# A change to a kernel

A Trainium2 kernel in Tile. Each change is traced through the code before it is run; then its result is given, and at the end why.

## The inputs

From the reference program:

~~~python
kernel_name = 'mk_adj_resnorm_d2_adj_512_871908'
def setup_inputs(seed: int = 0):
    np.random.seed(seed)
    _w = jnp.asarray
    def _rec_inputs():
        import jax
        import jax.numpy as jnp
        _gk = jax.random.key(seed)
        x = -0.001547 + 1.001 * jax.random.normal(jax.random.fold_in(_gk, 1), (128, 128, 512), jnp.float32)
        _a = jax.random.bernoulli(jax.random.fold_in(_gk, 2), 0.0625, (128, 128))
        _a = jnp.logical_or(_a, jnp.swapaxes(_a, -1, -2))
        _a = jnp.logical_or(_a, jnp.eye(128, dtype=bool))
        _af = _a.astype(jnp.float32)
        _af = _af * jax.random.uniform(jax.random.fold_in(_gk, 3), (128, 128), jnp.float32, 0.05, 0.237401)
        adj = _af
        return x, adj
    x, adj = _rec_inputs()
    def _L0_gnn_setup():
        import jax, jax.numpy as jnp
        import numpy as np
        key = jax.random.key(seed)
        k1, k2, k3, k4 = jax.random.split(key, 4)
        B, D, N = (4, 128, 512)
        scale = 1.0 / np.sqrt(2 * D)
        x = jax.random.normal(k1, (B, D, N), dtype=jnp.float32)
        W1 = jax.random.normal(k2, (D, D), dtype=jnp.float32) * scale
        W2 = jax.random.normal(k3, (D, D), dtype=jnp.float32) * scale
        b = jax.random.normal(k4, (D,), dtype=jnp.float32) * scale
        return {'x': x, 'W1': W1, 'W2': W2, 'b': b}
    _L0_gnn_all = _L0_gnn_setup()
    _L0_gnn_in = {k: v for k, v in _L0_gnn_all.items() if k in ('b', )}
    del _L0_gnn_all
    def _L1_gnn_setup():
        import jax, jax.numpy as jnp
        import numpy as np
        B, N, D, H = (16, 1025, 512, 8)
        LN_EPS = 1e-05
        def _make_mask(key, n):
            n_proto = n - 1
            adj = jax.random.bernoulli(key, 0.03, (n_proto, n_proto)).astype(jnp.float32)
            adj = jnp.clip(adj + adj.T + jnp.eye(n_proto, dtype=jnp.float32), 0.0, 1.0)
            mask = jnp.zeros((n, n), dtype=jnp.float32)
            mask = mask.at[0, :].set(1.0).at[:, 0].set(1.0)
            mask = mask.at[1:, 1:].set(adj)
            return mask
        key = jax.random.key(seed)
        ks = jax.random.split(key, 7)
        s = 1.0 / np.sqrt(D)
        return {'x': jax.random.normal(ks[0], (B, N, D), dtype=jnp.float32), 'w_qkv': jax.random.uniform(ks[1], (D, 3 * D), dtype=jnp.float32, minval=-s, maxval=s), 'w_proj': jax.random.uniform(ks[2], (D, D), dtype=jnp.float32, minval=-s, maxval=s), 'b_proj': jnp.zeros((D,), dtype=jnp.float32), 'ln_gamma': jnp.ones((D,), dtype=jnp.float32), 'ln_beta': jnp.zeros((D,), dtype=jnp.float32), 'attn_mask': _make_mask(ks[3], N)}
    _L1_gnn_all = _L1_gnn_setup()
    _L1_gnn_in = {k: v for k, v in _L1_gnn_all.items() if k in ('w_qkv', 'w_proj', 'b_proj', 'ln_gamma', 'ln_beta', )}
    del _L1_gnn_all
    return {
        "x": x,
        "adj": adj,
        "L0_gnn_b": _L0_gnn_in["b"],
        "L1_gnn_w_qkv": _L1_gnn_in["w_qkv"],
        "L1_gnn_w_proj": _L1_gnn_in["w_proj"],
        "L1_gnn_b_proj": _L1_gnn_in["b_proj"],
        "L1_gnn_ln_gamma": _L1_gnn_in["ln_gamma"],
        "L1_gnn_ln_beta": _L1_gnn_in["ln_beta"],
    }
~~~

## The kernel

This version passes the check below.

~~~python
from contextlib import ExitStack
import concourse.bass as bass
import concourse.tile as tile
from concourse import mybir
from concourse.masks import make_identity
from concourse._compat import with_exitstack
FP = mybir.dt.float32
AF = mybir.ActivationFunctionType
ALU = mybir.AluOpType
AX = mybir.AxisListType
H = 8
EPS = 1e-5
MASKED = -1e30
ORDER = ("p1", "p7", "p5", "p6", "p2", "p4", "p3")
B11, T1, B21, B22, T2, T3, T4 = range(7)
RIGHT = {"p1": B11, "p2": B21, "p3": B22, "p4": T4, "p5": T1, "p6": T2, "p7": T3}
BANK = {"p1": "a", "p2": "a", "p7": "c", "p4": "c", "p5": "d", "p3": "d", "p6": "b"}
@with_exitstack
def tile_adj_resnorm_d2(
    ctx: ExitStack,
    tc: tile.TileContext,
    x: bass.AP,
    adj: bass.AP,
    b0: bass.AP,
    w_qkv: bass.AP,
    w_proj: bass.AP,
    b_proj: bass.AP,
    ln_gamma: bass.AP,
    ln_beta: bass.AP,
    out: bass.AP,
):
    nc = tc.nc
    B, T, D = x.shape
    P = 128
    G = 4
    assert T == P and D == 512 and B % G == 0
    NG = B // G
    KC = D // P
    HD = D // H
    HP = H // 2
    scale = HD ** -0.5
    HT = 2 * P
    const = ctx.enter_context(tc.tile_pool(name="const", bufs=1))
    xpool = ctx.enter_context(tc.tile_pool(name="xpool", bufs=17))
    half = ctx.enter_context(tc.tile_pool(name="half", bufs=3))
    work = ctx.enter_context(tc.tile_pool(name="work", bufs=1))
    small = ctx.enter_context(tc.tile_pool(name="small", bufs=6))
    ps_b = ctx.enter_context(tc.tile_pool(name="ps_b", bufs=1, space=bass.MemoryType.PSUM))
    ps_2 = ctx.enter_context(tc.tile_pool(name="ps_2", bufs=1, space=bass.MemoryType.PSUM))
    ps_1 = ctx.enter_context(tc.tile_pool(name="ps_1", bufs=2, space=bass.MemoryType.PSUM))
    xt = {}
    def load_x(b):
        xt[b] = xpool.tile([P, D], FP, tag="xt", name=f"xt_{b}")
        nc.sync.dma_start(xt[b], x[b])
    adj_sb = const.tile([P, P], FP, name="adj_sb")
    b0_sb = const.tile([P, 1], FP, name="b0_sb")
    ident = const.tile([P, P], FP, name="ident")
    make_identity(nc, ident)
    mhalf = const.tile([P, 1], FP, name="mhalf")
    nc.vector.memset(mhalf, -0.5)
    W = {}
    def load_w(name, src):
        w = const.tile([P, 7, 2, HT], FP, name=f"w_{name}")
        W[name] = w
        s = src.rearrange("(h c p) (d f) -> h p d c f", p=P, c=2, d=2)
        for h in range(2):
            for d in range(2):
                nc.sync.dma_start(w[:, 2 * h + d], s[h, :, d])
    def weight_sums(name, engines, first=0):
        w = W[name]
        todo = [(T3, B22, T1), (T1, T1, B11), (T2, B22, T1), (T4, B21, T2)]
        for e, (o, i0, i1) in zip(engines, todo[first:]):
            e.tensor_tensor(w[:, o], w[:, i0], w[:, i1], op=ALU.subtract)
    def load_row(vec, name):
        t = const.tile([P, D], FP, name=name)
        nc.sync.dma_start(t, bass.AP(tensor=vec.tensor, offset=vec.offset, ap=[[0, P], [1, D]]))
        return t
    wsrc = {n: w_qkv[:, i * D : (i + 1) * D] for i, n in enumerate(("q", "k", "v"))}
    wsrc["o"] = w_proj
    nc.sync.dma_start(adj_sb, adj)
    load_x(0)
    load_x(1)
    nc.sync.dma_start(b0_sb, b0.rearrange("(p o) -> p o", o=1))
    load_x(2)
    load_x(3)
    load_w("q", wsrc["q"])
    load_w("k", wsrc["k"])
    load_x(4)
    beta_sb = load_row(ln_beta, "beta_sb")
    load_x(5)
    load_w("v", wsrc["v"])
    load_x(6)
    load_x(7)
    load_w("o", wsrc["o"])
    bproj_sb = load_row(b_proj, "bproj_sb")
    gamma_sb = load_row(ln_gamma, "gamma_sb")
    warm_ps = ps_1.tile([P, P], FP, tag="ps1", name="warm_ps")
    for _ in range(16):
        nc.tensor.transpose(warm_ps, ident, ident)
    adjT_ps = ps_1.tile([P, P], FP, tag="ps1", name="adjT_ps")
    nc.tensor.transpose(adjT_ps, adj_sb, ident)
    adjT = const.tile([P, P], FP, name="adjT")
    nc.scalar.copy(adjT, adjT_ps)
    mask = const.tile([P, P], FP, name="mask")
    mask_b = mask[:, None, :].to_broadcast([P, H, P])
    def stats(src, name):
        st = small.tile([P, 6], FP, tag="bnst", name=f"st_{name}")
        nc.vector.bn_stats(st, src)
        mv = small.tile([P, 2], FP, tag="mv", name=f"mv_{name}", bufs=8)
        nc.vector.bn_aggr(mv, st)
        return mv
    def rstd_of(mv, name):
        r = small.tile([P, 1], FP, tag="rstd", name=f"rstd_{name}", bufs=8)
        nc.gpsimd.tensor_scalar(r, mv[:, 1:2], EPS, None, op0=ALU.add)
        nc.gpsimd.tensor_tensor(r, r, mhalf, op=ALU.pow)
        return r
    norm0 = {}
    pa0 = {}
    def layer0_conv(b, ps=None):
        pa0[b] = ps_1.tile([P, D], FP, tag="ps1", name=f"pa_{b}") if ps is None else ps
        nc.tensor.matmul(pa0[b], adjT, xt[b], start=True, stop=True)
    def layer0_stats(b):
        mv = stats(xt[b], f"0_{b}")
        norm0[b] = mv, rstd_of(mv, f"0_{b}")
    def layer0_shift(b, eng=None):
        eng = eng or nc.gpsimd
        mv, rstd = norm0[b]
        r = small.tile([P, 1], FP, tag="r", name=f"r_{b}")
        nc.vector.tensor_reduce(r, pa0.pop(b), AX.X, ALU.max)
        eng.tensor_scalar(r, r, b0_sb, 0.0, op0=ALU.add, op1=ALU.max)
        m = small.tile([P, 1], FP, tag="m", name=f"m_{b}")
        eng.tensor_tensor(m, mv[:, 0:1], r, op=ALU.add)
        sh = small.tile([P, 1], FP, tag="sh", name=f"sh_{b}")
        eng.tensor_scalar(sh, r, m, rstd, op0=ALU.subtract, op1=ALU.mult)
        norm0[b] = rstd, sh
    def layer0_norm(b):
        rstd, sh = norm0.pop(b)
        nc.scalar.activation(xt[b], xt[b], AF.Identity, bias=sh, scale=rstd)
    xT = {}
    def transpose_x(b):
        h, j = b // 2, b % 2
        if h not in xT:
            xT[h] = half.tile([P, KC, HT], FP, tag="xT", name=f"xT_{h}")
        pt = ps_1.tile([P, KC, P], FP, tag="ps1", name=f"ptx_{b}")
        for c in range(KC):
            nc.tensor.transpose(pt[:, c, :], xt[b][:, c * P : (c + 1) * P], ident)
        nc.scalar.copy(xT[h][:, :, j * P : (j + 1) * P], pt)
    def add_beta(b):
        nc.gpsimd.tensor_tensor(xt[b], xt[b], beta_sb, op=ALU.add)
    lefts = {}
    def left_blocks(key, h0, h1):
        lefts[key] = {"p1": h0[:, 0:2, :], "p2": h0[:, 2:4, :], "a21": h1[:, 0:2, :], "p4": h1[:, 2:4, :]}
    def left_sums(key):
        s = lefts[key]
        def make(p, tag, i0, i1, op, bufs=1):
            s[p] = work.tile([P, 2, HT], FP, tag=tag, name=f"{tag}_{key[0]}{key[1]}", bufs=bufs)
            nc.vector.tensor_tensor(s[p], s[i0], s[i1], op=op)
        make("p7", "s3", "p1", "a21", ALU.subtract)
        make("p5", "s1", "a21", "p4", ALU.add)
        make("p6", "s2", "p5", "p1", ALU.subtract)
        make("p3", "s4", "p2", "p6", ALU.subtract, bufs=2)
    class Block:
        def __init__(self, name, w, left, transposed, dst):
            self.name, self.w, self.left, self.transposed = name, W[w], left, transposed
            self.dst = dst
            self.bank, self.t = {}, {}
        def tmp(self, n):
            self.t[n] = work.tile([P, 2, HT], FP, tag=f"b{n}", name=f"b{n}_{self.name}")
            return self.t[n]
        def multiply(self, p):
            bank, first = BANK[p], BANK[p] not in self.bank
            if first:
                self.bank[bank] = ps_b.tile([P, 2, HT], FP, tag=f"bank_{bank}", name=f"ps{bank}_{self.name}")
            ps, a, w = self.bank[bank], self.left[p], self.w[:, RIGHT[p]]
            for c in range(2):
                cs = slice(c * P, (c + 1) * P)
                for kc in range(2):
                    lhsT, rhs = (w[:, kc, cs], a[:, kc, :]) if self.transposed else (a[:, kc, cs], w[:, kc, :])
                    nc.tensor.matmul(
                        ps[:, c, :], lhsT, rhs, start=(first and c == 0 and kc == 0),
                        stop=(c == 1 and kc == 1), skip_group_check=True,
                    )
        def step(self, p):
            self.multiply(p)
            bank, t = self.bank, self.t
            add = lambda o, i0, i1: nc.vector.tensor_tensor(o, i0, i1, op=ALU.add)
            if p == "p1":
                nc.scalar.copy(self.tmp("t1"), bank["a"])
            elif p == "p7":
                nc.scalar.copy(self.tmp("t7"), bank["c"])
            elif p == "p5":
                add(self.tmp("t57"), bank["d"], t["t7"])
            elif p == "p6":
                add(self.tmp("u2"), bank["b"], t["t1"])
                add(self.dst(1, 1), t["t57"], t["u2"])
            elif p == "p2":
                nc.scalar.copy(self.dst(0, 0), bank["a"])
            elif p == "p4":
                add(self.dst(1, 0), bank["c"], t["u2"])
            elif p == "p3":
                add(self.dst(0, 1), bank["d"], t["u2"])
    qT, kT, vv, oT, oo = {}, {}, {}, {}, {}
    def qk_block(name, store, g):
        for h in (2 * g, 2 * g + 1):
            store[h] = half.tile([P, KC, HT], FP, tag="qkv", name=f"{name}T_{h}", bufs=8)
        dst = lambda t, d: store[2 * g + t][:, 2 * d : 2 * d + 2, :]
        return Block(f"{name}{g}", name, lefts["x", g], True, dst)
    def row_block(name, w, store, left, g, tag, bufs):
        for h in (2 * g, 2 * g + 1):
            store[h] = half.tile([P, 2, D], FP, tag=tag, name=f"{name}_{h}", bufs=bufs)
        dst = lambda t, d: store[2 * g + t][:, :, d * HT : (d + 1) * HT]
        return Block(f"{name}{g}", w, left, False, dst)
    E = {}
    def scores(b):
        h, j = b // 2, b % 2
        ts = slice(j * P, (j + 1) * P)
        psc = ps_2.tile([P, 2, HP, P], FP, tag="ps2", name=f"psc_{b}")
        for hp in range(HP):
            for s in range(2):
                rs = slice(s * HD, (s + 1) * HD)
                nc.tensor.matmul(psc[:, s, hp, :], qT[h][rs, hp, ts], kT[h][rs, hp, ts], start=True, stop=True)
        e = work.tile([P, H, P], FP, tag="e", name=f"e_{b}", bufs=2)
        nc.vector.scalar_tensor_tensor(
            e, psc.rearrange("p s a m -> p (s a) m"), scale, mask_b, op0=ALU.mult, op1=ALU.add,
        )
        nmax = small.tile([P, H], FP, tag="nmax", name=f"nmax_{b}", bufs=2)
        nc.vector.tensor_reduce(nmax, e, AX.X, ALU.max, negate=True)
        E[b] = e, nmax
    def exps(b):
        e, nmax = E[b]
        sums = small.tile([P, H], FP, tag="sums", name=f"sums_{b}", bufs=2)
        for j in range(H):
            nc.scalar.activation(
                e[:, j, :], e[:, j, :], AF.Exp, bias=nmax[:, j : j + 1], accum_out=sums[:, j : j + 1],
            )
        E[b] = e, sums
    def normalize(b):
        e, sums = E[b]
        rsum = small.tile([P, H], FP, tag="rsum", name=f"rsum_{b}", bufs=2)
        nc.vector.reciprocal(rsum, sums)
        nc.vector.tensor_tensor(e, e, rsum[:, :, None].to_broadcast([P, H, P]), op=ALU.mult)
    eT = {}
    def transpose_e(b):
        e, _ = E.pop(b)
        ppt = ps_2.tile([P, H, P], FP, tag="ps2", name=f"ppt_{b}")
        for j in range(H):
            nc.tensor.transpose(ppt[:, j, :], e[:, j, :], ident)
        eT[b] = work.tile([P, H, P], FP, tag="eT", name=f"eT_{b}")
        nc.scalar.copy(eT[b], ppt)
    def attend(b):
        h, j = b // 2, b % 2
        if j == 0:
            oT[h] = half.tile([P, KC, HT], FP, tag="oT", name=f"oT_{h}")
        et = eT.pop(b)
        pav = ps_1.tile([P, HP, P], FP, tag="ps1", name=f"pav_{b}")
        for hp in range(HP):
            for s in range(2):
                hd = 2 * hp + s
                nc.tensor.matmul(
                    pav[s * HD : (s + 1) * HD, hp, :], vv[h][:, j, hd * HD : (hd + 1) * HD],
                    et[:, s * HP + hp, :], start=True, stop=True,
                )
        nc.scalar.copy(oT[h][:, :, j * P : (j + 1) * P], pav)
    F = {}
    def end1(b):
        o = oo[b // 2][:, b % 2, :]
        nc.vector.tensor_tensor(o, o, bproj_sb, op=ALU.add)
        mv = stats(o, f"1_{b}")
        F[b] = mv, rstd_of(mv, f"1_{b}")
    def end2(b):
        o = oo[b // 2][:, b % 2, :]
        mv, rstd = F[b]
        t = work.tile([P, D], FP, tag="t", name=f"t_{b}", bufs=2)
        nc.vector.scalar_tensor_tensor(t, o, mv[:, 0:1], gamma_sb, op0=ALU.subtract, op1=ALU.mult)
        nc.vector.scalar_tensor_tensor(t, t, rstd, o, op0=ALU.mult, op1=ALU.add)
        y = xt[b]
        nc.vector.tensor_tensor(y, t, y, op=ALU.add)
        mv2 = stats(y, f"2_{b}")
        rstd2 = rstd_of(mv2, f"2_{b}")
        sh = small.tile([P, 1], FP, tag="sh2", name=f"sh2_{b}")
        nc.gpsimd.tensor_scalar(sh, mv2[:, 0:1], rstd2, -1.0, op0=ALU.mult, op1=ALU.mult)
        F[b] = rstd2, sh
    def end3(b):
        rstd2, sh = F.pop(b)
        y = xt.pop(b)
        nc.scalar.activation(y, y, AF.Identity, bias=sh, scale=rstd2)
        nc.sync.dma_start(out[b], y)
    wo = W["o"]
    def plain_o(b):
        raise NotImplementedError
    events = []
    def at(i, k, f, *a):
        events.append(((i, k), len(events), f, a))
    def x_sums(g):
        left_blocks(("x", g), xT[2 * g], xT[2 * g + 1])
        left_sums(("x", g))
    def o_sums(g):
        left_blocks(("o", g), oT[2 * g], oT[2 * g + 1])
        left_sums(("o", g))
    def block_at(slot, make, order=ORDER):
        box = []
        at(slot, -0.5, lambda: box.append(make()))
        for k, p in enumerate(order):
            at(slot, k, lambda p=p: box[0].step(p))
    for b in range(B):
        g, j = b // G, b % G
        at(b, 1.1, scores, b)
        at(b, 2.1, exps, b)
        at(b, 5.1, normalize, b)
        at(b + 1, 3.1, transpose_e, b)
        at(b + 1, 5.2, attend, b)
        if g >= 1:
            early = b == G
            pre = G * (g - 2) + 2 + j
            if b >= 2 * G:
                at(pre - 2, 6.1, load_x, b)
            at(pre - 1 + early, 2.2, layer0_conv, b)
            at(pre - 1 + early, 2.3, layer0_stats, b)
            at(pre - 1 + early, 2.4, layer0_shift, b)
            at(pre, 0.1 + 3 * early, layer0_norm, b)
            at(pre, 4.1, transpose_x, b)
            at(pre, 5.3, add_beta, b)
        post = G * (g + 1) + 2 + j
        at(post, 0.2, end1, b)
        at(post, 3.2, end2, b)
        at(post, 6.2, end3, b)
    for g in range(NG):
        if g >= 1:
            at(G * (g - 1) + 1, 6.3, x_sums, g)
        order = ORDER if g else ("p1", "p2", "p7", "p5", "p6", "p4", "p3")
        block_at(G * (g - 1) + 2, lambda g=g: qk_block("q", qT, g), order)
        block_at(G * (g - 1) + 3, lambda g=g: qk_block("k", kT, g))
        block_at(G * g, lambda g=g: row_block("v", "v", vv, lefts["x", g], g, "qkv", 8))
        at(G * (g + 1), 6.3, o_sums, g)
        block_at(G * (g + 1) + 1, lambda g=g: row_block("o", "o", oo, lefts["o", g], g, "o", 3))
    V, GP = nc.vector, nc.gpsimd
    for b, bank in enumerate("abcd"):
        layer0_conv(b, ps_b.tile([P, D], FP, tag=f"bank_{bank}", name=f"pa_{b}"))
    layer0_stats(0)
    layer0_stats(1)
    weight_sums("q", [GP, GP])
    layer0_shift(0, V)
    layer0_norm(0)
    transpose_x(0)
    layer0_stats(2)
    layer0_shift(1, V)
    layer0_norm(1)
    transpose_x(1)
    layer0_stats(3)
    layer0_shift(2, V)
    layer0_norm(2)
    layer0_shift(3, V)
    layer0_norm(3)
    weight_sums("q", [V, V], 2)
    V.tensor_scalar(mask, adj_sb, 0.0, MASKED, op0=ALU.is_equal, op1=ALU.mult)
    xT[1] = half.tile([P, KC, HT], FP, tag="xT", name="xT_1")
    left_blocks(("x", 0), xT[0], xT[1])
    at(-2, -0.3, transpose_x, 2)
    at(-2, 0.1, transpose_x, 3)
    at(-2, 0.2, left_sums, ("x", 0))
    at(-2, 3.3, lambda: [add_beta(b) for b in range(G)])
    at(-2, 3.5, weight_sums, "k", [GP, GP, GP, GP])
    at(-1, 3.5, weight_sums, "v", [GP, GP, GP, GP])
    at(0, 4.5, weight_sums, "o", [GP, GP, GP, GP])
    for _, _, f, a in sorted(events, key=lambda e: e[:2]):
        f(*a)
    last = {}
    for i in list(nc.cur_bb.bb.instructions):
        if i.engine in last:
            tc.add_manual_dep(
                i, last[i.engine],
                mybir.DependencyInfo(mybir.DependencyClass.NoSync, mybir.DependencyReason.DATA),
                reason="order",
            )
        last[i.engine] = i.name
_INS = [
    "x", "adj", "L0_gnn_b", "L1_gnn_w_qkv", "L1_gnn_w_proj", "L1_gnn_b_proj",
    "L1_gnn_ln_gamma", "L1_gnn_ln_beta",
]
def kernel(**inputs):
    import numpy as _np
    import concourse.bacc as _bacc
    import concourse.tile as _tile
    from concourse.bass_utils import run_bass_kernel_spmd as _run
    nc = _bacc.Bacc("TRN2", target_bir_lowering=False, num_devices=1)
    arrays, args = {}, []
    for name in _INS:
        a = _np.ascontiguousarray(inputs[name])
        arrays[f"in_{name}_dram"] = a
        args.append(nc.dram_tensor(f"in_{name}_dram", a.shape, mybir.dt.from_np(a.dtype), kind="ExternalInput").ap())
    args.append(nc.dram_tensor("out_dram", inputs["x"].shape, FP, kind="ExternalOutput").ap())
    with _tile.TileContext(nc) as tc:
        tile_adj_resnorm_d2(tc, *args)
    r = _run(nc, [arrays], core_ids=[0])
    return r.results[0]["out_dram"]
~~~

## The check

Each version is built for the chip and then run in the instruction-level simulator with its race detector on. The run must end, and the outputs must be finite and agree with the reference within bounds. A version can fail by a data race, a semaphore race, a deadlock, NaN or inf, wrong values, a read of memory that it has not written, or a refusal by the build. The simulator fills memory that was never written with NaN and refuses most reads of bytes that still belong to an earlier tile. Tile gives a tile its slot at its first write; tiles of one tag take their slots in the order in which the code first writes them, while other ready work may be reordered; a deadlock over slots is found when the kernel is built.

## Change 1, to the kernel above

~~~diff
--- before.py
+++ after.py
@@ -12,7 +12,8 @@
 EPS = 1e-5
 MASKED = -1e30
 ORDER = ("p1", "p7", "p5", "p6", "p2", "p4", "p3")
-B11, T1, B21, B22, T2, T3, T4 = range(7)
+B11, T1, B21, B22, T2, T3, T4, KEPT = range(8)
+B12 = {"q": T1, "k": T1, "v": T1, "o": KEPT}
 RIGHT = {"p1": B11, "p2": B21, "p3": B22, "p4": T4, "p5": T1, "p6": T2, "p7": T3}
 BANK = {"p1": "a", "p2": "a", "p7": "c", "p4": "c", "p5": "d", "p3": "d", "p6": "b"}
 @with_exitstack
@@ -60,15 +61,15 @@
     nc.vector.memset(mhalf, -0.5)
     W = {}
     def load_w(name, src):
-        w = const.tile([P, 7, 2, HT], FP, name=f"w_{name}")
+        w = const.tile([P, 8 if name == "o" else 7, 2, HT], FP, name=f"w_{name}")
         W[name] = w
         s = src.rearrange("(h c p) (d f) -> h p d c f", p=P, c=2, d=2)
         for h in range(2):
             for d in range(2):
-                nc.sync.dma_start(w[:, 2 * h + d], s[h, :, d])
+                nc.sync.dma_start(w[:, B12[name] if (h, d) == (0, 1) else 2 * h + d], s[h, :, d])
     def weight_sums(name, engines, first=0):
-        w = W[name]
-        todo = [(T3, B22, T1), (T1, T1, B11), (T2, B22, T1), (T4, B21, T2)]
+        w, b12 = W[name], B12[name]
+        todo = [(T3, B22, b12), (T1, b12, B11), (T2, B22, T1), (T4, B21, T2)]
         for e, (o, i0, i1) in zip(engines, todo[first:]):
             e.tensor_tensor(w[:, o], w[:, i0], w[:, i1], op=ALU.subtract)
     def load_row(vec, name):
@@ -81,22 +82,17 @@
     load_x(0)
     load_x(1)
     nc.sync.dma_start(b0_sb, b0.rearrange("(p o) -> p o", o=1))
-    load_x(2)
-    load_x(3)
+    for b in range(2, G + 2):
+        load_x(b)
     load_w("q", wsrc["q"])
     load_w("k", wsrc["k"])
-    load_x(4)
     beta_sb = load_row(ln_beta, "beta_sb")
-    load_x(5)
     load_w("v", wsrc["v"])
-    load_x(6)
-    load_x(7)
+    load_x(G + 2)
+    load_x(G + 3)
     load_w("o", wsrc["o"])
     bproj_sb = load_row(b_proj, "bproj_sb")
     gamma_sb = load_row(ln_gamma, "gamma_sb")
-    warm_ps = ps_1.tile([P, P], FP, tag="ps1", name="warm_ps")
-    for _ in range(16):
-        nc.tensor.transpose(warm_ps, ident, ident)
     adjT_ps = ps_1.tile([P, P], FP, tag="ps1", name="adjT_ps")
     nc.tensor.transpose(adjT_ps, adj_sb, ident)
     adjT = const.tile([P, P], FP, name="adjT")
@@ -261,20 +257,20 @@
                     et[:, s * HP + hp, :], start=True, stop=True,
                 )
         nc.scalar.copy(oT[h][:, :, j * P : (j + 1) * P], pav)
-    F = {}
+    F, PO = {}, {}
     def end1(b):
         o = oo[b // 2][:, b % 2, :]
-        nc.vector.tensor_tensor(o, o, bproj_sb, op=ALU.add)
+        nc.vector.tensor_tensor(o, PO.pop(b, o), bproj_sb, op=ALU.add)
         mv = stats(o, f"1_{b}")
         F[b] = mv, rstd_of(mv, f"1_{b}")
     def end2(b):
         o = oo[b // 2][:, b % 2, :]
         mv, rstd = F[b]
         t = work.tile([P, D], FP, tag="t", name=f"t_{b}", bufs=2)
+        y = xt[b]
         nc.vector.scalar_tensor_tensor(t, o, mv[:, 0:1], gamma_sb, op0=ALU.subtract, op1=ALU.mult)
-        nc.vector.scalar_tensor_tensor(t, t, rstd, o, op0=ALU.mult, op1=ALU.add)
-        y = xt[b]
-        nc.vector.tensor_tensor(y, t, y, op=ALU.add)
+        (nc.gpsimd if b >= B - 2 * G else nc.vector).tensor_tensor(y, o, y, op=ALU.add)
+        nc.vector.scalar_tensor_tensor(y, t, rstd, y, op0=ALU.mult, op1=ALU.add)
         mv2 = stats(y, f"2_{b}")
         rstd2 = rstd_of(mv2, f"2_{b}")
         sh = small.tile([P, 1], FP, tag="sh2", name=f"sh2_{b}")
@@ -285,9 +281,19 @@
         y = xt.pop(b)
         nc.scalar.activation(y, y, AF.Identity, bias=sh, scale=rstd2)
         nc.sync.dma_start(out[b], y)
-    wo = W["o"]
     def plain_o(b):
-        raise NotImplementedError
+        h, j = b // 2, b % 2
+        if h not in oo:
+            oo[h] = half.tile([P, 2, D], FP, tag="o", name=f"o_{h}")
+        po = ps_1.tile([P, D], FP, tag="ps1", name=f"po_{b}")
+        for d in range(2):
+            for kc in range(KC):
+                w = W["o"][:, ((B11, KEPT), (B21, B22))[kc // 2][d], kc % 2]
+                nc.tensor.matmul(
+                    po[:, d * HT : (d + 1) * HT], oT[h][:, kc, j * P : (j + 1) * P], w,
+                    start=(d == 0 and kc == 0), stop=(d == 1 and kc == KC - 1), skip_group_check=True,
+                )
+        PO[b] = po
     events = []
     def at(i, k, f, *a):
         events.append(((i, k), len(events), f, a))
@@ -297,67 +303,105 @@
     def o_sums(g):
         left_blocks(("o", g), oT[2 * g], oT[2 * g + 1])
         left_sums(("o", g))
-    def block_at(slot, make, order=ORDER):
+    def block_at(make, places):
         box = []
-        at(slot, -0.5, lambda: box.append(make()))
-        for k, p in enumerate(order):
-            at(slot, k, lambda p=p: box[0].step(p))
+        at(places[0][0], places[0][1] - 0.5, lambda: box.append(make()))
+        for i, k, p in places:
+            at(i, k, lambda p=p: box[0].step(p))
+    in_slot = lambda i, order=ORDER: [(i, k, p) for k, p in enumerate(order)]
+    first_tail = B - G
     for b in range(B):
         g, j = b // G, b % G
-        at(b, 1.1, scores, b)
-        at(b, 2.1, exps, b)
-        at(b, 5.1, normalize, b)
-        at(b + 1, 3.1, transpose_e, b)
-        at(b + 1, 5.2, attend, b)
+        if b < first_tail:
+            at(b, 1.1, scores, b)
+            at(b, 2.1, exps, b)
+            at(b, 5.1, normalize, b)
+        if b + 1 < first_tail:
+            at(b + 1, 3.1, transpose_e, b)
+            at(b + 1, 5.2, attend, b)
+        elif b + 1 == first_tail:
+            at(b, 5.6, transpose_e, b)
+            at(b, 6.6, attend, b)
         if g >= 1:
-            early = b == G
             pre = G * (g - 2) + 2 + j
             if b >= 2 * G:
                 at(pre - 2, 6.1, load_x, b)
-            at(pre - 1 + early, 2.2, layer0_conv, b)
+            if b >= G + 2:
+                at(pre - 1, 2.2, layer0_conv, b)
+            early = b == G
             at(pre - 1 + early, 2.3, layer0_stats, b)
             at(pre - 1 + early, 2.4, layer0_shift, b)
             at(pre, 0.1 + 3 * early, layer0_norm, b)
             at(pre, 4.1, transpose_x, b)
             at(pre, 5.3, add_beta, b)
         post = G * (g + 1) + 2 + j
-        at(post, 0.2, end1, b)
-        at(post, 3.2, end2, b)
-        at(post, 6.2, end3, b)
+        if g < NG - 3:
+            at(post, 0.2, end1, b)
+            at(post, 3.2, end2, b)
+            at(post, 6.2, end3, b)
+        elif g == NG - 3:
+            post = G * (g + 1) + 2 + j // 2
+            at(post, 0.2 + j % 2 * 3, end1, b)
+            at(post, 2.2 + j % 2 * 3, end2, b)
+            at(post, 4.2 + j % 2 * 2, end3, b)
+    v_block = lambda g: row_block("v", "v", vv, lefts["x", g], g, "qkv", 8)
+    o_block = lambda g: row_block("o", "o", oo, lefts["o", g], g, "o", 3)
     for g in range(NG):
         if g >= 1:
             at(G * (g - 1) + 1, 6.3, x_sums, g)
         order = ORDER if g else ("p1", "p2", "p7", "p5", "p6", "p4", "p3")
-        block_at(G * (g - 1) + 2, lambda g=g: qk_block("q", qT, g), order)
-        block_at(G * (g - 1) + 3, lambda g=g: qk_block("k", kT, g))
-        block_at(G * g, lambda g=g: row_block("v", "v", vv, lefts["x", g], g, "qkv", 8))
-        at(G * (g + 1), 6.3, o_sums, g)
-        block_at(G * (g + 1) + 1, lambda g=g: row_block("o", "o", oo, lefts["o", g], g, "o", 3))
+        block_at(lambda g=g: qk_block("q", qT, g), in_slot(G * (g - 1) + 2, order))
+        block_at(lambda g=g: qk_block("k", kT, g), in_slot(G * (g - 1) + 3))
+        places = in_slot(G * g)
+        if g == 0:
+            places = [(i // 7, i % 7, p) for i, p in zip((0, 2, 4, 6, 7, 9, 11), ORDER)]
+        if g < NG - 1:
+            block_at(lambda g=g: v_block(g), places)
+        if g < NG - 2:
+            at(G * (g + 1), 6.3, o_sums, g)
+            block_at(lambda g=g: o_block(g), in_slot(G * (g + 1) + 1))
+    def tail():
+        a, b, c, d = range(B - 4, B)
+        s, t, u, w = range(B - 8, B - 4)
+        o_sums(NG - 2)
+        o = o_block(NG - 2)
+        o.step("p1"); o.step("p7"); scores(a); exps(a); o.step("p5"); o.step("p6"); normalize(a)
+        scores(b); exps(b); o.step("p2"); o.step("p4"); transpose_e(a); normalize(b); o.step("p3")
+        v = v_block(NG - 1)
+        v.step("p1"); end1(s); v.step("p7"); end2(s); v.step("p5"); end1(t); v.step("p6"); end3(s)
+        v.step("p2"); end2(t); v.step("p4"); end1(u); v.step("p3"); end3(t)
+        scores(c); exps(c); attend(a); end2(u); transpose_e(b); plain_o(a); end1(w); end3(u)
+        attend(b); end2(w); normalize(c); scores(d); exps(d); plain_o(b); end1(a); end3(w)
+        transpose_e(c); end2(a); end1(b); normalize(d); end3(a); attend(c); end2(b)
+        plain_o(c); end3(b); transpose_e(d); end1(c); attend(d); end2(c); plain_o(d); end3(c)
+        end1(d); end2(d); end3(d)
+    at(first_tail, 0, tail)
     V, GP = nc.vector, nc.gpsimd
     for b, bank in enumerate("abcd"):
         layer0_conv(b, ps_b.tile([P, D], FP, tag=f"bank_{bank}", name=f"pa_{b}"))
-    layer0_stats(0)
-    layer0_stats(1)
-    weight_sums("q", [GP, GP])
+    start_ps = ps_2.tile([P, 2, D], FP, tag="ps2", name="start_ps")
+    for b in range(3):
+        layer0_stats(b)
     layer0_shift(0, V)
     layer0_norm(0)
     transpose_x(0)
-    layer0_stats(2)
+    layer0_conv(G, start_ps[:, 0])
     layer0_shift(1, V)
     layer0_norm(1)
     transpose_x(1)
+    layer0_conv(G + 1, start_ps[:, 1])
     layer0_stats(3)
     layer0_shift(2, V)
     layer0_norm(2)
     layer0_shift(3, V)
     layer0_norm(3)
-    weight_sums("q", [V, V], 2)
+    weight_sums("q", [GP, GP, V, V])
     V.tensor_scalar(mask, adj_sb, 0.0, MASKED, op0=ALU.is_equal, op1=ALU.mult)
     xT[1] = half.tile([P, KC, HT], FP, tag="xT", name="xT_1")
     left_blocks(("x", 0), xT[0], xT[1])
-    at(-2, -0.3, transpose_x, 2)
-    at(-2, 0.1, transpose_x, 3)
-    at(-2, 0.2, left_sums, ("x", 0))
+    at(-2, 0.1, transpose_x, 2)
+    at(-2, 0.2, transpose_x, 3)
+    at(-2, 0.3, left_sums, ("x", 0))
     at(-2, 3.3, lambda: [add_beta(b) for b in range(G)])
     at(-2, 3.5, weight_sums, "k", [GP, GP, GP, GP])
     at(-1, 3.5, weight_sums, "v", [GP, GP, GP, GP])
~~~

### Trace

1. Hunks in order.
- `KEPT` = 7 and `B12`: `w_o` gets an eighth block, and its B12 is loaded there.
- `weight_sums` reads `b12`.
- `load_x` order changes, and the `warm_ps` transposes (tag ps1) are removed.
- `end1` may read PSUM `PO[b]`; `end2` is re-associated, with the add on GpSimd for b ≥ 120.
- `plain_o`: new matmuls into `po` (ps1) and new `o_{h}` tiles in `half`, tag "o".
- Schedule: `block_at` places, `first_tail` = 124, g = 29 compressed, v block 0 spread over slots 0–1, and `tail`.
- Prologue: `start_ps` (ps2) for convs 4 and 5; q sums in one call; transposes 2 and 3 moved.
Sizes: B = 128, NG = 32.

2. Weights. For "o", B12 lands in block 7. T3 = B22 − B12, T1 = B12 − B11, T2 = B22 − T1, T4 = B21 − T2, which are the old values. T1 is written by the second entry before the third reads it. For q, `[GP, GP, V, V]` covers all four entries before the first q matmul.

3. `plain_o` arithmetic. kc//2 picks the row half, kc%2 the chunk and d the column half: `((B11, KEPT), (B21, B22))`. B11, B21, B22 and KEPT are never outputs in `todo`, so they hold the raw weights. `po` is 512 fp32, one bank. `start` is set only at d=0, kc=0. The Trainium skill, "PSUM — Partial Sum Buffer", states that this clears the written-bits of the whole bank. The d=1, kc=0 matmul therefore overwrites columns 256–511, and later ones accumulate. lhsT is `oT[h][:, kc, j*P:...]`, written by `attend(b)`, which precedes each `plain_o(b)` in `tail`.

4. `end1` and `end2`. `end1` has one PSUM input (`po`) and one SBUF input on VectorE, which is legal, and it is the first writer of `o`. In `end2`, y = o + y, then y = t·rstd + y, the same sum as before. The GpSimd operands `o` and `y` are both SBUF.

5. Tag "o" buffer count. `half` is declared `bufs=3`. `row_block` passes `bufs=3` for tag "o", and `plain_o` passes none, so it takes 3. The two requests agree.

6. Tag "o" slots. Group 29's block (slot 121) writes o_58 and o_59. Their readers run at post = 122 (b = 116, 117) and 123 (b = 118, 119), so both are free before `tail`. There o_61 is first written at p6 and o_60 at p2. o_62 is first written at `end1(a)` and takes the third slot. o_63 is first written at `end1(c)`, after `end2(t)` and `end2(w)` released o_60 and o_61.

7. Does ps1 (2 slots) jam in `tail`? Order of first writes and readers:
- pav_a, copied at once.
- po_a, live until `end1(a)`.
- pav_b, second slot, copied at once.
- po_b, second slot; two are live.
- `end1(a)`, `end1(b)` release both.
- pav_c, po_c, `end1(c)`, pav_d, po_d.
On VectorE, `end1(a)` follows `normalize(c)` and the ops of `scores(d)`. Those depend on TensorE work issued before `plain_o(b)`. No third ps1 tile is written while two are live.

8. Tags e (2), eT (1) and ps2 (1) in `tail`. e_123 is released by `transpose_e` at (123, 5.6), with `attend` at (123, 6.6). e_a and e_b are written next, and e_a is released at `transpose_e(a)`. `scores(c)` takes that slot, `transpose_e(b)` precedes `scores(d)`, and so at most two are live. eT_a waits for v block 31 and is read by `attend(a)` before `transpose_e(b)` writes eT_b. The same alternation holds for c and d. Each psc and ppt is read straight after it is written. `nmax`, `sums` and `rsum` follow e with two slots.

9. oT (3 slots). oT_60 and oT_61 are read by `o_sums(30)` and o block 30. oT_62 and oT_63 are written after that block ends.

10. Left sums: s1, s2, s3 have 1 slot and s4 has 2. `x_sums(31)` runs at (121, 6.3), after o block 29's p3 at (121, 6.0). It writes s3_x31, s1_x31, s2_x31 and s4_x31. Readers are q31 (slot 122), k31 (slot 123) and v31. In the old schedule v31 ran at slot 124, steps 0–6, and only then came `o_sums(30)` at (124, 6.3). That order let the single slots be handed over.

11. The new order: `if g < NG - 1` removes the scheduled v31 block. `tail` opens with `o_sums(NG - 2)`, and `v = v_block(NG - 1)` comes four lines later. `v_block` passes `lefts["x", 31]`, a different key from ("o", 30), so it holds the x31 tiles. Does s3_o30 find a slot? `make("p7", "s3", ...)` uses `bufs=1` in `work`. The slot belongs to s3_x31 until `v.step("p7")` reads it with `a = self.left[p]`. So the VectorE write of s3_o30 waits on v31's p7 matmuls.

12. Can those matmuls run first? The closing loop chains each engine's instructions with `add_manual_dep(..., reason="order")`. On TensorE the written order is o.p1, o.p7, and later v.p1, v.p7. o.p7 reads s3_o30. The cycle is: s3_o30 write → needs v.p7 → after o.p7 → needs s3_o30. It also closes without the manual edges. Tag `bank_c` has one slot and is first written in code order, so psc_o30 comes before psc_v31, and psc_o30's first write is o.p7. The same cycle stands for s1 (p5, `bank_d`) and s2 (p6, `bank_b`). s4 has two slots and closes. This slot deadlock holds on every schedule.

13. Prologue, briefly. `start_ps` holds ps2 until `layer0_shift(4)` at (−2, 2.4) and `layer0_shift(5)` at (−2, 2.4); for b = 5, pre = −1. The first psc is at slot 0, so it is free in time. Each half is its own bank, with `start=True`. q0's p2 at (−2, 1) reads only xT_0. The sums at (−2, 0.3) follow transposes 2 and 3 and precede p7 at (−2, 2). Removing `warm_ps` drops only a wait on `ident`, which the adjT transpose has itself.

14. Spread v0: p1 (0,0), p7 (0,2), p5 (0,4), p6 (0,6), p2 (1,0), p4 (1,2), p3 (1,4). `attend(0)` at (1, 5.2) and `x_sums(1)` at (1, 6.3) both come later. The next bank user, q1, is at slot 2.

15. Space. `w_o` grows by 2 × 256 × 4 = 2048 bytes per partition. In KiB: const about 65, xpool 34, half 3·4 + 8·4 + 3·4 + 3·4 = 68, work 10 + 8 + 8 + 4 + 4 = 34, small about 2. The total is about 203 of 208. In bytes: 66624 + 34816 + 69632 + 34816 = 205888, plus under 2500 for small, which is below about 212,800.

16. Weighing. The values, operands and space checks all close. The one fault found is the order `o_sums(NG - 2)` before `v_block(NG - 1)`, with single-slot s1, s2 and s3 still owed to v31. It is certain on every schedule, and the forecast is a slot deadlock found at build time.

Verdict before the run: it deadlocks (chance of passing: 3 in 100).

### Result

The version deadlocked.

~~~text
DeadlockException: Deadlock detected!
Tile s3_o30_18301 (needed by I-18302, InstTensorTensor from kernel.py::153) is waiting for a slot of tag 's3' of pool 'work' (bufs=1); all of that tag's slots are held by s3_x31_17995.
If the tiles on a line above must be live at the same time, raise bufs= for their tag or give some of them another tag.
  line 436, in kernel: with _tile.TileContext(nc) as tc:
~~~

## Trying a fix

Steps 11 and 12 found it: I-18302 writes s3_o30_18301, while s3_x31_17995 holds the one slot of tag s3. A repair must issue all of v31 before `o_sums(NG - 2)`. Second slots for s1, s2, s3 cost 6144 bytes, too much beside step 15's 205888 plus `small`.

~~~diff
--- before.py
+++ after.py
@@ -364,11 +364,12 @@
         a, b, c, d = range(B - 4, B)
         s, t, u, w = range(B - 8, B - 4)
+        v = v_block(NG - 1)
+        v.step("p1"); v.step("p7"); scores(a); exps(a); v.step("p5"); v.step("p6"); normalize(a)
+        scores(b); exps(b); v.step("p2"); v.step("p4"); transpose_e(a); normalize(b); v.step("p3")
         o_sums(NG - 2)
         o = o_block(NG - 2)
-        o.step("p1"); o.step("p7"); scores(a); exps(a); o.step("p5"); o.step("p6"); normalize(a)
-        scores(b); exps(b); o.step("p2"); o.step("p4"); transpose_e(a); normalize(b); o.step("p3")
-        v = v_block(NG - 1)
-        v.step("p1"); end1(s); v.step("p7"); end2(s); v.step("p5"); end1(t); v.step("p6"); end3(s)
-        v.step("p2"); end2(t); v.step("p4"); end1(u); v.step("p3"); end3(t)
+        for p in ORDER:
+            o.step(p)
+        end1(s); end2(s); end1(t); end3(s); end2(t); end1(u); end3(t)
         scores(c); exps(c); attend(a); end2(u); transpose_e(b); plain_o(a); end1(w); end3(u)
         attend(b); end2(w); normalize(c); scores(d); exps(d); plain_o(b); end1(a); end3(w)
~~~

Every reader of the x31 sums now precedes the o30 sums in code, so each single slot is handed over along the engine chains. The end calls follow o30's p3, which completes o_60. Tiles v_62 and v_63 take slots freed by group 30's `scores` and `attend`; e, eT, oT and PSUM tags keep their order. Space is unchanged. The remaining risk is a fault elsewhere that the build stop hid, chiefly the prologue. Chance of passing: 88 in 100.

The patched version passed the check.

The run confirms the order: with v31 ahead of `o_sums(NG - 2)` the build finds slots and the check passes; the patched version was not run on a chip. The patch cures the fault. It gives up the interleaving of v31's steps with the end calls. "must issue all of v31" is false: only p7, p5 and p6 read the single slots. "PSUM tags keep their order" is false of `bank_a` to `bank_d`: v31's bank tiles are now first written before o30's, while the `ps1` and `ps2` tiles keep their order. "205888" should be 206848; 6144 more reaches 212992 before `small`.

## Why change 1 failed

A one-slot tag passes to a new tile only after the last reader of the old one, and the closing loop fixes each engine's order as written. That reader must therefore not be ordered behind the first write of the new tile, nor behind anything that waits for that write, such as a reader of the new tile. The rule comes from `bufs=1` in `make` and the `add_manual_dep` loop.

Before the change, v31's p7 stood at (124, 1) and `o_sums(30)` at (124, 6.3), so the slot was handed over in time.

On a chip. The build stops while the instructions are being ordered, so no program exists and nothing reaches a chip.

On a chip. The build stops while the instructions are being ordered, so no program exists and nothing reaches a chip.

The trace in hindsight. Steps 11 and 12 decided it.

Step 15 is false in "66624" for `const`. Weights take 29 × 2048 = 59392, rows 3 × 2048 = 6144 and four square tiles 4 × 512 = 2048, giving 67584 before `b0_sb` and `mhalf`. The total "205888" becomes 206848, still below about 212,800. In KiB, the step's "const about 65" is 66 and its "about 203" is about 204.

The message shows only `s3`. Step 12's matching cycles on `s1` and `s2`, and its claim that the cycle closes without the manual edges, follow from the code, but no run tested them alone. The patched version lacks these cycles, since v31's p7, p5 and p6 stand before `o_sums(NG - 2)`.

To carry over. When a hand-written schedule moves a consumer later, list every tag it still reads and check whether a new tile of that tag is written before it while all of the tag's slots are held. If the new tile needs the slot that the moved consumer must release, and that consumer is ordered behind the new tile's first write or a reader of it, the slot is never released.
